# A change to a kernel

A Trainium2 kernel in Tile. Each change is traced through the code before it is run; then its result is given, and at the end why.

## The inputs

The reference program's inputs, by name, type and shape:

~~~text
x: float32 [8, 256, 256]
ctx_2048: float32 [8, 77, 512]
mask_BxS2_ik0: int32 [8, 77]
g_xattn: float32 [2]
g_ffn: float32 [2]
L0_xattn_b: float32 [1]
L0_ffn_gate_w: float32 [64, 256]
L0_ffn_gate_bias: float32 [64]
L0_ffn_Wg: float32 [64, 176, 256]
L0_ffn_Wu: float32 [64, 176, 256]
L0_ffn_Wd: float32 [64, 256, 176]
L0_ffn_Sg: float32 [352, 256]
L0_ffn_Su: float32 [352, 256]
L0_ffn_Sd: float32 [256, 352]
L1_xattn_w_qkv: float32 [768, 256]
L1_xattn_w_proj: float32 [256, 256]
L1_xattn_b_proj: float32 [256]
L1_ffn_norm_w: float32 [256]
L1_ffn_w1: float32 [1024, 256]
L1_ffn_w3: float32 [1024, 256]
L1_ffn_w2: float32 [256, 1024]
L1_ffn_gate_w: float32 [8, 256]
L1_ffn_a1: float32 [8, 16, 256]
L1_ffn_b1: float32 [8, 1024, 16]
L1_ffn_a3: float32 [8, 16, 256]
L1_ffn_b3: float32 [8, 1024, 16]
L1_ffn_a2: float32 [8, 16, 1024]
L1_ffn_b2: float32 [8, 256, 16]
~~~

## The kernel

This version passes the check below. Parts that the changes do not touch are left out, as marked.

~~~python
import numpy as np
from contextlib import ExitStack
import concourse.bass as bass
import concourse.tile as tile
from concourse import mybir
from concourse.masks import make_identity
from concourse._compat import with_exitstack
F32 = mybir.dt.float32
F32R = mybir.dt.float32r
BF = mybir.dt.bfloat16
F16 = mybir.dt.float16
I32 = mybir.dt.int32
AF = mybir.ActivationFunctionType
ALU = mybir.AluOpType
AX = mybir.AxisListType
PSUM = bass.MemoryType.PSUM
P = 128
B, S, D = 8, 256, 256
T = B * S
NT = T // P
KC = 77
KP = 78
# ... lines 23 to 30 stand in the diff
class K:
    pass
def consts(k):
    nc, cp = k.nc, k.cpool
    k.identf = cp.tile([P, P], F32, name="identf")
    make_identity(nc, k.identf)
    k.identb = cp.tile([P, P], BF, name="identb")
    nc.vector.tensor_copy(k.identb, k.identf)
    k.onesb = cp.tile([P, P], BF, name="onesb")
    nc.vector.memset(k.onesb, 1.0)
# ... lines 41 to 54 stand in the diff
    k.negh = cp.tile([P, 2], F32, name="negh")
    nc.vector.memset(k.negh, -0.5)
    k.ones64 = cp.tile([P, E], F32, name="ones64")
    nc.vector.memset(k.ones64, 1.0)
    g = cp.tile([P, 4], F32, name="g")
    nc.sync.dma_start(g[:, 0:2], k.gx.partition_broadcast(P))
    nc.sync.dma_start(g[:, 2:4], k.gf.partition_broadcast(P))
    k.tg = cp.tile([P, 4], F32, name="tg")
    nc.scalar.activation(k.tg, g, AF.Tanh)
    k.bb = cp.tile([P, 1], F32, name="bb")
    nc.sync.dma_start(k.bb, k.b0.partition_broadcast(P))
def lnstats(k, xt, pool, n=2):
    nc = k.nc
    st = pool.tile([P, n, 6], F32, name="lnst")
    mv = pool.tile([P, n, 2], F32, name="lnmv")
    for j in range(n):
        nc.vector.bn_stats(st[:, j, :], xt[:, j, :])
    for j in range(n):
        nc.vector.bn_aggr(mv[:, j, :], st[:, j, :])
    ve = pool.tile([P, n], F32, name="lnve")
    nc.vector.tensor_scalar(ve, mv[:, :, 1], 1e-5, None, ALU.add)
# ... lines 76 to 78 left out
def phase1(k, tc):
    nc = k.nc
    with ExitStack() as ctx:
        wp = ctx.enter_context(tc.tile_pool(name="p1w", bufs=1))
        sp = ctx.enter_context(tc.tile_pool(name="p1s", bufs=4))
        bp = ctx.enter_context(tc.tile_pool(name="p1b", bufs=2))
        psS = ctx.enter_context(tc.tile_pool(name="psS", bufs=2, space=PSUM))
        psP = ctx.enter_context(tc.tile_pool(name="psP", bufs=1, space=PSUM))
        psO = ctx.enter_context(tc.tile_pool(name="psO", bufs=1, space=PSUM))
        psT = ctx.enter_context(tc.tile_pool(name="psT", bufs=1, space=PSUM))
        kbd = wp.tile([P, B, 2, 4 * KC], F32, name="kbd")
        nc.gpsimd.memset(kbd, 0.0)
        vaug = wp.tile([KC, B, 8, 33], F32, name="vaug")
        nc.gpsimd.memset(vaug[:, :, :, 32:33].rearrange("p b h o -> p (b h o)"), 1.0)
        mski = wp.tile([1, B, KC], I32, name="mski")
        mskb = wp.tile([1, B, 4, KC], BF, name="mskb")
        gw = wp.tile([P, 2, E], F32, name="gw")
        gbias = wp.tile([P, E], F32, name="gbias")
        nc.sync.dma_start(mski, k.mask.rearrange("(o b) q -> o b q", o=1))
        for j in range(2):
            nc.vector.tensor_scalar(mskb[:, :, j, :], mski, 1.0, 1e30, ALU.subtract, ALU.mult)
        nc.vector.tensor_copy(mskb[:, :, 2:4, :], mskb[:, :, 0:2, :])
        def loads(b):
            nc.sync.dma_start(k.x1[:, 2 * b:2 * b + 2, :], k.x[b * S:(b + 1) * S, :].rearrange("(n p) d -> p n d", p=P))
# ... lines 103 to 112 left out
        scq = wp.tile([P, 2, 4, E], F32, name="scq")
        gsx = wp.tile([P, 4, 16], F32, name="gsx")
# ... lines 115 to 119 left out
        def attn(b):
            xt = k.x1[:, 2 * b:2 * b + 2, :]
            mv, rs = lnstats(k, xt, sp)
            rss = sp.tile([P, 2], F32, name="rss")
            nc.vector.tensor_scalar(rss, rs, SC0, None, ALU.mult)
            h = bp.tile([P, 2, D], F32, name="h0")
            for j in range(2):
                nc.vector.tensor_scalar(h[:, j, :], xt[:, j, :], mv[:, j, 0:1], rss[:, j:j + 1],
                                        ALU.subtract, ALU.mult)
            tp = psT.tile([P, 2, S], F32, name="tp")
            for c in range(2):
                for j in range(2):
                    nc.tensor.transpose(tp[:, c, j * P:(j + 1) * P], h[:, j, c * P:(c + 1) * P], k.identf)
            qT = bp.tile([P, 2, S], F32, name="qT")
            nc.scalar.copy(qT, tp)
            for j in range(2):
                sps = psS.tile([P, 2, 512], F32, name="sps")
                for c in range(2):
                    nc.tensor.matmul(sps[:, c, 0:308], k.onesb[0:1, :],
# ... lines 139 to 142 left out
                nm = sp.tile([P, 2, 4], F32, name="nm")
                nc.vector.tensor_reduce(nm, sv, AX.X, ALU.max)
                nmb = sp.tile([P, 2, 4], F32, name="nmb")
                nc.vector.tensor_scalar(nmb, nm, k.bb, -1.0, ALU.add, ALU.mult)
                ex = bp.tile([P, 2, 4, KC], F32, name="ex")
                nc.vector.scalar_tensor_tensor(ex, sv, k.bb, nmb.unsqueeze(3).to_broadcast([P, 2, 4, KC]),
                                               ALU.add, ALU.add)
                ee = bp.tile([P, 8, KC], F32, name="ee")
                nc.scalar.activation(ee, ex.rearrange("p c h q -> p (c h) q"), AF.Exp)
                pt = psP.tile([KC, 8, P], F32, name="pt")
                for hh in range(8):
                    nc.tensor.transpose(pt[:, hh, :], ee[:, hh, :], k.identf)
# ... lines 155 to 163 left out
                nc.vector.tensor_scalar(rg, rc, k.tg[:, 0:1], None, ALU.mult)
                on = bp.tile([P, 8, 32], F32, name="on")
                nc.vector.tensor_tensor(on, o[:, :, 0:32], rg.unsqueeze(2).to_broadcast([P, 8, 32]), ALU.mult)
                nc.gpsimd.tensor_tensor(xt[:, j, :], on.rearrange("p h d -> p (h d)"), xt[:, j, :], ALU.add)
        def router(b):
            xt = k.x1[:, 2 * b:2 * b + 2, :]
            mv, rs = lnstats(k, xt, sp)
            h = bp.tile([P, 2, D], F32, name="h1")
            for j in range(2):
                nc.vector.tensor_scalar(h[:, j, :], xt[:, j, :], mv[:, j, 0:1], rs[:, j:j + 1],
                                        ALU.subtract, ALU.mult)
            nc.sync.dma_start(k.hd[b * S:(b + 1) * S, :].rearrange("(n p) d -> p n d", p=P), h)
            tp = psT.tile([P, 2, S], F32, name="tp")
            for c in range(2):
                for j in range(2):
                    nc.tensor.transpose(tp[:, c, j * P:(j + 1) * P], h[:, j, c * P:(c + 1) * P], k.identf)
            nc.scalar.copy(k.hT[:, :, b * S:(b + 1) * S], tp)
            lg = psO.tile([P, 2, E], F32, name="o")
            for j in range(2):
                for c in range(2):
                    nc.tensor.matmul(lg[:, j, :], k.hT[:, c, b * S + j * P: b * S + (j + 1) * P], gw[:, c, :],
# ... lines 185 to 188 left out
        def select(q):
            sc = scq[:, q % 2]
            nc.vector.tensor_scalar(sc, sc, 1.0, None, ALU.add)
            scr = bp.tile([P, 4, E], F32, name="scr")
            nc.vector.reciprocal(scr, sc)
            sf = bp.tile([P, 4, E], F32, name="sf")
            nc.vector.tensor_tensor(sf, scr, gbias.unsqueeze(1).to_broadcast([P, 4, E]), ALU.add)
# ... lines 196 to 212 left out
            nc.vector.tensor_tensor(gsx[:, :, 0:8], M1.rearrange("p (t g) o -> p t (g o)", t=4),
                                    m1.rearrange("p (t g) o -> p t (g o)", t=4), ALU.add)
# ... lines 215 to 221 left out
            mk = bp.tile([P, 4, E], F32, name="mk")
            nc.vector.tensor_tensor(mk.rearrange("p t (g a) -> p (t g) a", a=8),
                                    sf.rearrange("p t (g a) -> p (t g) a", a=8),
                                    gm.rearrange("p t g -> p (t g)").unsqueeze(2).to_broadcast([P, 32, 8]), ALU.mult)
            nc.vector.tensor_scalar(mk, mk, 0.0, None, ALU.add)
            rp = bp.tile([P, 4, E], F32, name="rp")
            for j in range(4):
                nc.vector.max(mx[:, j, :], mk[:, j, :])
                nc.vector.match_replace(rp[:, j, :], mx[:, j, :], mk[:, j, :], -3e38)
            sel = k.sel[:, 4 * q:4 * q + 4, :]
            nc.vector.tensor_scalar(sel, rp, -2e38, None, ALU.is_lt)
            nc.vector.tensor_copy(selb[:, 4 * q:4 * q + 4, :], sel)
            ws = bp.tile([P, 4, E], F32, name="ws")
            nc.vector.tensor_tensor(ws, sel, scr, ALU.mult)
            den = sp.tile([P, 4], F32, name="den")
            nc.vector.tensor_reduce(den, ws, AX.X, ALU.add)
            nc.vector.tensor_scalar(den, den, 1e-20, None, ALU.add)
            rd = sp.tile([P, 4], F32, name="rd")
            nc.vector.reciprocal(rd, den)
            nc.vector.tensor_scalar(rd, rd, 2.5, k.tg[:, 2:3], ALU.mult, ALU.mult)
            nc.vector.tensor_tensor(k.w64[:, 4 * q:4 * q + 4, :], ws, rd.unsqueeze(2).to_broadcast([P, 4, E]), ALU.mult)
            rk = psO.tile([P, 4, E], F32, name="o")
            for j in range(4):
                t = 4 * q + j
                nc.tensor.matmul(rk[:, j, :], k.trilt, selb[:, t, :], start=True, stop=False)
                nc.tensor.matmul(rk[:, j, :], k.onesb, cum[:, t, :], start=False, stop=True)
                nc.vector.tensor_tensor(cum[:, t + 1, :], cum[:, t, :], selb[:, t, :], ALU.add)
            nc.scalar.copy(k.rank[:, 4 * q:4 * q + 4, :], rk)
        for b in range(B):
            attn(b)
            if b >= 1:
                router(b - 1)
            if b >= 2 and b % 2 == 0:
                select(b // 2 - 1)
        router(B - 1)
        select(3)
def dispatch(k, tc):
    nc = k.nc
    with ExitStack() as ctx:
        sp = ctx.enter_context(tc.tile_pool(name="ds", bufs=1))
        op = ctx.enter_context(tc.tile_pool(name="do", bufs=4))
        ps = ctx.enter_context(tc.tile_pool(name="dps", bufs=1, space=PSUM))
# ... lines 264 to 295 stand in the diff
        for t in range(NT):
            nc.vector.max(k.v8[:, t, :], pe[:, t, :])
        nc.vector.tensor_scalar(k.posi, k.v8, -1.0, None, ALU.add)
        hi = sp.tile([P, NT, 8], I32, name="hi")
        lo = sp.tile([P, NT, 8], I32, name="lo")
        nc.vector.tensor_single_scalar(hi, k.posi, 7, ALU.arith_shift_right)
        nc.vector.tensor_single_scalar(lo, k.posi, 127, ALU.bitwise_and)
        hif = sp.tile([P, NT, 8], F32, name="hif")
        lof = sp.tile([P, NT, 8], F32, name="lof")
        nc.vector.tensor_copy(hif, hi)
        nc.vector.tensor_copy(lof, lo)
        ip = ps.tile([P, NSP], F32, name="ip")
# ... lines 308 to 314 stand in the diff
                nc.tensor.matmul(ip, bt, a, start=(t == 0 and j == 0), stop=(t == NT - 1 and j == 7))
        nc.vector.tensor_copy(k.idx, ip)
SCH = [(0, 118), (118, 118), (236, 116)]
def shared(k, tc):
    nc = k.nc
    with ExitStack() as ctx:
        wp = ctx.enter_context(tc.tile_pool(name="shw", bufs=1))
        bp = ctx.enter_context(tc.tile_pool(name="shb", bufs=2))
        ps = ctx.enter_context(tc.tile_pool(name="shps", bufs=1, space=PSUM))
        sgu = wp.tile([P, 2, 2, SI], F32, name="sgu")
        nc.sync.dma_start(sgu[:, :, 0, :], k.sgT.rearrange("(c p) i -> p c i", p=P))
        nc.sync.dma_start(sgu[:, :, 1, :], k.suT.rearrange("(c p) i -> p c i", p=P))
        sd = wp.tile([118, 3, D], F32, name="sd")
        for m, (o, n) in enumerate(SCH):
            nc.sync.dma_start(sd[0:n, m, :], k.sdT[o:o + n, :])
        for gq in range(4):
            at = bp.tile([118, 3, 512], F32, name="at")
            for m, (o, n) in enumerate(SCH):
                gp = ps.tile([118, 512], F32, name="gp")
                up = ps.tile([118, 512], F32, name="up")
                for w, pt in ((0, gp), (1, up)):
                    for c in range(2):
                        nc.tensor.matmul(pt[0:n, :], sgu[:, c, w, o:o + n], k.hT[:, c, gq * 512:(gq + 1) * 512],
                                         start=(c == 0), stop=(c == 1))
                sg = bp.tile([118, 512], F32, name="sg")
                nc.scalar.activation(sg[0:n, :], gp[0:n, :], AF.Silu)
                nc.vector.tensor_tensor(at[0:n, m, :], sg[0:n, :], up[0:n, :], ALU.mult)
            for j in range(4):
                yp = ps.tile([P, D], F32, name="yp")
                for m, (o, n) in enumerate(SCH):
# ... lines 345 to 397 stand in the diff
        for t in range(NT):
            for j in range(8):
                junk = jp.tile([P, E], F32, name="junk")
                nc.vector.scalar_tensor_tensor(junk, k.pe[:, t, :], k.v8[:, t, j:j + 1], k.w64[:, t, :],
                                               ALU.is_equal, ALU.mult, accum_out=k.wk[:, t, j:j + 1])
def split(k, hi, lo, src, sc=1.0, eng='act'):
    nc = k.nc
    if eng == 'act':
        nc.scalar.activation(hi, src, AF.Copy, scale=sc)
    else:
        nc.vector.tensor_scalar(hi, src, sc, None, ALU.mult)
    if sc == 1.0:
        nc.vector.tensor_tensor(lo, src, hi.bitcast(F32), ALU.subtract)
    else:
        nc.vector.scalar_tensor_tensor(lo, src, sc, hi.bitcast(F32), ALU.mult, ALU.subtract)
def mm3(k, out, lh, ll, rh, rl, start, stop, **kw):
    mm = k.nc.tensor.matmul
# ... lines 415 to 417 left out
def attn1(k, tc):
    nc = k.nc
    with ExitStack() as ctx:
        wp = ctx.enter_context(tc.tile_pool(name="aw", bufs=1))
        sp = ctx.enter_context(tc.tile_pool(name="as", bufs=4))
        bp = ctx.enter_context(tc.tile_pool(name="ab", bufs=2))
        yp = ctx.enter_context(tc.tile_pool(name="ay", bufs=4))
        dp = ctx.enter_context(tc.tile_pool(name="ad", bufs=2, space=bass.MemoryType.DRAM))
        psM = ctx.enter_context(tc.tile_pool(name="aM", bufs=2, space=PSUM))
        psS = ctx.enter_context(tc.tile_pool(name="aS", bufs=2, space=PSUM))
        psT = ctx.enter_context(tc.tile_pool(name="aT", bufs=2, space=PSUM))
        psC = ctx.enter_context(tc.tile_pool(name="aC", bufs=1, space=PSUM))
        psV = ctx.enter_context(tc.tile_pool(name="aV", bufs=1, space=PSUM))
        bpr = wp.tile([P, D], F32, name="bpr")
        nc.sync.dma_start(bpr, k.bproj.partition_broadcast(P))
        nc.vector.tensor_scalar(bpr, bpr, k.tg[:, 1:2], None, ALU.mult)
        wqh = wp.tile([P, 2, 768], F32R, name="wqh")
        wql = wp.tile([P, 2, 768], F32R, name="wql")
        wph = wp.tile([P, 2, D], F32R, name="wph")
        wpl = wp.tile([P, 2, D], F32R, name="wpl")
        for c in range(2):
# ... lines 439 to 441 left out
            split(k, wqh[:, c, 0:512], wql[:, c, 0:512], s1)
# ... lines 443 to 445 left out
            split(k, wqh[:, c, 512:768], wql[:, c, 512:768], s2[:, 0:256])
            split(k, wph[:, c, :], wpl[:, c, :], s2[:, 256:512])
        gw1 = wp.tile([P, 2, 8], F32, name="gw1")
        nc.sync.dma_start(gw1, k.gate1T.rearrange("(c p) e -> p c e", p=P))
        nw = wp.tile([P, 2], F32, name="nw")
        nc.sync.dma_start(nw, k.normw.rearrange("(c p) -> p c", p=P))
        io8 = wp.tile([P, 8], F32, name="io8")
        nc.vector.tensor_copy(io8, k.iota[:, 0:8])
        NB3 = 3
        kTs, qTs, vas, vcs = [], [], [], []
        for i in range(NB3):
            a = wp.tile([P, 8, KP + S], F32R, name=f"kT{i}")
            for o in (32, 96):
                nc.vector.tensor_copy(a[o:o + 32].rearrange("p a b -> p (a b)"),
                                      k.onesb[o:o + 32, 0:1].to_broadcast([32, 8 * (KP + S)]))
            kTs.append(a)
            a = wp.tile([P, 8, S], F32R, name=f"qT{i}")
            qTs.append(a)
            a = wp.tile([P, 2, 16, 32], F32, name=f"va{i}")
            nc.gpsimd.memset(a, 0.0)
            nc.gpsimd.memset(a[:, :, :, 16:17], 1.0)
            vas.append(a)
            a = wp.tile([KC, 16, 32], F32, name=f"vc{i}")
            nc.gpsimd.memset(a, 0.0)
            nc.gpsimd.memset(a[:, :, 16:17], 1.0)
            vcs.append(a)
        st = {}
        def combine(b):
            for t in (2 * b, 2 * b + 1):
                for j in range(8):
                    yg = yp.tile([P, D], F32, name="yg")
                    nc.gpsimd.indirect_dma_start(out=yg, out_offset=None, in_=k.yd,
                                                 in_offset=bass.IndirectOffsetOnAxis(ap=k.posi[:, t, j:j + 1], axis=0))
                    nc.vector.scalar_tensor_tensor(k.x1[:, t, :], yg, k.wk[:, t, j:j + 1], k.x1[:, t, :],
                                                   ALU.mult, ALU.add)
        def spread(dst, hi, lo, n, nm, order):
            dr = dp.tile([2, P, n], F32, name="sp" + nm)
# ... lines 483 to 489 left out
        def prep(b):
            i = b % NB3
            xt = k.x1[:, 2 * b:2 * b + 2, :]
            h = bp.tile([P, 2, D], F32, name="h")
            hh = bp.tile([P, 2, S], F32R, name="hh", bufs=1)
            hl = bp.tile([P, 2, S], F32R, name="hl", bufs=1)
            kh = bp.tile([P, 2, KP + S], F32R, name="kh", bufs=1)
# ... lines 497 to 499 left out
            def p0():
# ... lines 501 to 509 left out
            def p1():
                tp = psM.tile([P, 2, S], F32, name="m")
# ... lines 512 to 533 left out
            def p4():
                m = psM.tile([P, 2, 256], F32, name="m")
                for j in range(2):
                    for c in range(2):
                        js = slice(j * P, (j + 1) * P)
# ... lines 539 to 599 left out
        def fin(b):
# ... lines 601 to 640 left out
            def f1():
                tp = psM.tile([P, 2, S], F32, name="m")
# ... lines 643 to 648 left out
            ex = bp.tile([P, 2, 2, 8, 16], BF, name="fex")
            def f2():
# ... lines 651 to 667 left out
                ix = sp.tile([P, 2, 8], mybir.dt.uint32, name="fix")
# ... lines 669 to 728 left out
def ffn1(k, tc):
    nc = k.nc
    FC = 8
    with ExitStack() as ctx:
        wp = ctx.enter_context(tc.tile_pool(name="fwp", bufs=1))
        bp = ctx.enter_context(tc.tile_pool(name="fb", bufs=2))
        gp = ctx.enter_context(tc.tile_pool(name="fg", bufs=1))
        psh = ctx.enter_context(tc.tile_pool(name="fh", bufs=2, space=PSUM))
        pso = ctx.enter_context(tc.tile_pool(name="fo", bufs=1, space=PSUM))
        psq = ctx.enter_context(tc.tile_pool(name="fqp", bufs=1, space=PSUM))
        wh = wp.tile([P, FC, 1152], F32R, name="wh")
        wl = wp.tile([P, FC, 1152], F32R, name="wl")
# ... lines 741 to 744 left out
        for g in range(4):
# ... lines 746 to 753 left out
            for i in range(2):
                rp = psh.tile([P, 512], F32, name="h1")
# ... lines 756 to 775 left out
            def base(f):
                fs = slice(f * P, (f + 1) * P)
                if g == 0:
                    split(k, wh[:, f, :], wl[:, f, :], k.fw[f][0])
                    if f + 2 < FC:
                        k.fw.append(ffn1_weights(k, f + 2))
                hp = [psh.tile([P, 512], F32, name=f"h{1 + 2 * i}") for i in range(2)]
                for i in range(2):
                    for c in range(2):
                        o = slice(i * 256 + c * P, i * 256 + (c + 1) * P)
                        mm3(k, hp[i], wh[:, f, o], wl[:, f, o], th[:, c, :], tl[:, c, :],
                            start=(c == 0), stop=False)
                st[f] = hp, []
            def lora(f, kk):
                fs = slice(f * P, (f + 1) * P)
                hp, aw = st[f]
                for i in range(2):
                    o = slice(512 + i * P, 640 + i * P)
                    mm3(k, hp[i], wh[:, f, o], wl[:, f, o], rmh[:, i, kk, :], rml[:, i, kk, :],
                        start=False, stop=True, skip_group_check=(kk == 1))
                s = bp.tile([P, 512], F32, name="s")
                nc.scalar.activation(s, hp[0], AF.Silu)
                a = bp.tile([P, 512], F32, name="a")
                nc.vector.tensor_tensor(a, s, hp[1], ALU.mult)
                awk = bp.tile([P, 512], F32, name="aw", bufs=3)
                nc.gpsimd.tensor_tensor(awk, a, wb[:, kk, :], ALU.mult)
                h_ = bp.tile([P, 512], F32R, name=f"ah{kk}", bufs=2 - kk)
                l_ = bp.tile([P, 512], F32R, name=f"al{kk}", bufs=2 - kk)
                split(k, h_, l_, awk)
                aw.append((awk, h_, l_))
            def down(f):
                hp, aw = st[f]
                at = bp.tile([P, 512], F32, name="at", bufs=1)
                nc.vector.tensor_tensor(at, aw[0][0], aw[1][0], ALU.add)
                ath = bp.tile([P, 512], F32R, name="ath", bufs=1)
                atl = bp.tile([P, 512], F32R, name="atl", bufs=1)
                split(k, ath, atl, at)
                for kk in range(2):
                    mm3(k, q[kk], wh[:, f, 1024:1152], wl[:, f, 1024:1152], aw[kk][1], aw[kk][2],
                        start=(f == 0), stop=(f == FC - 1))
                for j in range(4):
                    js = slice(j * P, (j + 1) * P)
                    mm3(k, op_[:, j, :], ath[:, js], atl[:, js], wh[:, f, 768:1024], wl[:, f, 768:1024],
                        start=(f == 0 and j % 2 == 0), stop=False, skip_group_check=True)
            base(0)
            lora(0, 0)
            for f in range(FC):
                if f + 1 < FC:
                    base(f + 1)
# ... lines 825 to 827 left out
                down(f)
            qm = [bp.tile([P, 512], F32, name="s") for i in range(2)]
            for kk in range(2):
                nc.vector.scalar_tensor_tensor(qm[kk], q[kk], 2.0, k.mk[:, kk, sl], ALU.mult, ALU.mult)
            qt = bp.tile([P, 512], F32, name="aw", bufs=3)
            nc.vector.tensor_tensor(qt, qm[0], qm[1], ALU.add)
            qh = gp.tile([P, 512], F32R, name="qh", bufs=1)
            ql = gp.tile([P, 512], F32R, name="ql", bufs=1)
            split(k, qh, ql, qt)
            y = gp.tile([P, 4, D], F32, name="y")
            for j in range(4):
                js = slice(j * P, (j + 1) * P)
                mm3(k, op_[:, j, :], qh[:, js], ql[:, js], uh[:, 512:768], ul[:, 512:768], start=False, stop=True, skip_group_check=True)
                nc.vector.scalar_tensor_tensor(y[:, j, :], op_[:, j, :], k.tg[:, 3:4], k.x1[:, 4 * g + j, :], ALU.mult, ALU.add)
            nc.sync.dma_start(k.out[sl, :].rearrange("(n p) d -> p n d", p=P), y)
def ffn1_weights(k, f):
    nc = k.nc
    t = k.fwp.tile([P, 1152], F32, name="fst")
    fs = slice(f * P, (f + 1) * P)
# ... lines 847 to 855 left out
    for i, an in enumerate(('a1T', 'a3T')):
        nc.sync.dma_start(u[:, i * 256:i * 256 + 256].rearrange("p (c f) -> p c f", c=2),
                          getattr(k, an).rearrange("(c p) f -> p c f", p=P))
    nc.sync.dma_start(u[:, 512:768], k.b2c)
    return t, u
def body(ctx, tc, aps, out, dbg=None, upto=9):
    k = K()
    nc = k.nc = tc.nc
    k.out = out
    for n, a in aps.items():
        setattr(k, n, a)
    k.cpool = ctx.enter_context(tc.tile_pool(name="cpool", bufs=1))
    k.dpool = ctx.enter_context(tc.tile_pool(name="dpool", bufs=1, space=bass.MemoryType.DRAM))
    pp = ctx.enter_context(tc.tile_pool(name="persist", bufs=1))
    consts(k)
    k.x1 = pp.tile([P, NT, D], F32, name="x1")
    k.v8 = pp.tile([P, NT, 8], F32, name="v8")
# ... lines 873 to 880 stand in the diff
        k.selb = rp.tile([P, NT, E], BF, name="selb")
# ... lines 882 to 890 stand in the diff
        experts(k, tc)
    k.mk = pp.tile([P, 2, T], BF, name="mk")
    k.wn = pp.tile([P, NT, 2], F32, name="wn")
    k.ts = pp.tile([P, 2, T], F32, name="ts")
    k.fwp = ctx.enter_context(tc.tile_pool(name="fweights", bufs=2))
    k.fw = [ffn1_weights(k, f) for f in range(2)]
    attn1(k, tc)
    if dbg:
        for n, ap in dbg.items():
            nc.sync.dma_start(ap, getattr(k, n))
    ffn1(k, tc)
def prep(i):
    c = np.ascontiguousarray
    f = lambda n: np.asarray(i[n])
    ctx = f('ctx_2048')
    d = {
        'x': f('x').reshape(T, D),
        'kT': ctx[:, :, :256].transpose(0, 2, 1),
        'v': ctx[:, :, 256:],
        'mask': f('mask_BxS2_ik0'),
        'gx': f('g_xattn'), 'gf': f('g_ffn'), 'b0': f('L0_xattn_b'),
        'gateT': f('L0_ffn_gate_w').T, 'gb': f('L0_ffn_gate_bias'),
    }
    wgu = np.concatenate([f('L0_ffn_Wg'), f('L0_ffn_Wu')], 1)
    d['wguT'] = wgu.transpose(0, 2, 1).reshape(E, 2, P, 2 * EI).transpose(0, 2, 1, 3)
    d['wdT'] = f('L0_ffn_Wd').transpose(0, 2, 1).reshape(E, 2, EH, D).transpose(0, 2, 1, 3)
    d['sgT'], d['suT'], d['sdT'] = f('L0_ffn_Sg').T, f('L0_ffn_Su').T, f('L0_ffn_Sd').T
# ... lines 918 to 921 left out
    d['wqkvT'] = np.concatenate([w[:256][perm], w[256:512][perm], w[512:]], 0).T
    d['wprojT'], d['bproj'] = f('L1_xattn_w_proj').T, f('L1_xattn_b_proj')
    d['gate1T'], d['normw'] = f('L1_ffn_gate_w').T, f('L1_ffn_norm_w')
    d['w1T'], d['w3T'], d['w2T'] = f('L1_ffn_w1').T, f('L1_ffn_w3').T, f('L1_ffn_w2').T
    d['a1T'], d['a3T'] = f('L1_ffn_a1').reshape(P, D).T, f('L1_ffn_a3').reshape(P, D).T
    d['b1c'], d['b3c'] = [f(n).transpose(0, 2, 1).reshape(P, 1024) for n in ('L1_ffn_b1', 'L1_ffn_b3')]
    d['a2T'] = f('L1_ffn_a2').reshape(P, 1024).T
    d['b2c'] = f('L1_ffn_b2').transpose(0, 2, 1).reshape(P, D)
    return {n: c(a) for n, a in d.items()}
@with_exitstack
def tile_program(ctx: ExitStack, tc: tile.TileContext, aps, out):
    body(ctx, tc, aps, out)
def kernel(**inputs):
# ... lines 935 to 938 left out
    aps = {n: nc.dram_tensor("in_" + n, a.shape, mybir.dt.from_np(a.dtype), kind="ExternalInput").ap()
           for n, a in arrays.items()}
    out = nc.dram_tensor("out_0", (T, D), F32, kind="ExternalOutput").ap()
    with tile.TileContext(nc, schedule_with_timeline_sim=True) as tc:
        tile_program(tc, aps, out)
    r = run_bass_kernel_spmd(nc, [{"in_" + n: a for n, a in arrays.items()}], core_ids=[0])
    return r.results[0]["out_0"].reshape(B, S, D)
~~~

## The check

Each version is built for the chip and then run in the instruction-level simulator with its race detector on. The run must end, and the outputs must be finite and agree with the reference within bounds. A version can fail by a data race, a semaphore race, a deadlock, NaN or inf, wrong values, a read of memory that it has not written, or a refusal by the build. The simulator fills memory that was never written with NaN and refuses most reads of bytes that still belong to an earlier tile. Tile gives a tile its slot at its first write; tiles of one tag take their slots in the order in which the code first writes them, while other ready work may be reordered; a deadlock over slots is found when the kernel is built. The race detector takes semaphore waits and drains, with what follows from them, as order. Queue order serves between TensorE's matmuls and transposes, except in the row-tile case below; on another engine it does not order a compute instruction's write after an earlier compute instruction's read, whatever the distance. It also counts as data races, when nothing orders them, two engines on one PSUM bank and 32-partition quadrant, reads included; two matmuls from different row tiles of one tiling mode into one bank and quadrant; and two Pool instructions in which different Q7 cores both read or both write the same 16 partitions, the cores being counted from each operand's start partition. A wait on an engine's compute instruction covers its earlier compute instructions. Most reads of SBUF or PSUM bytes last written under another tensor's name are refused, padding included.

## Change 1, to the kernel above

~~~diff
--- before.py
+++ after.py
@@ -23,8 +23,11 @@
 E, EI, TOPK = 64, 176, 8
 EH = EI // 2
 SI = 352
-NSLOT = (T * TOPK + E * (P - 1)) // P
-NSP = 192
+U = 4
+NIT = ((T * TOPK + E * (P - 1)) // P + U - 1) // U
+NSP = (NIT + 1) * U
+EW = 4 * EI + 2 * D
+RH, RL = 4, 6
 SC0 = 32 ** -0.5
 def bc(ap, shape):
     return ap.to_broadcast(shape)
@@ -41,14 +44,9 @@
     k.trilt = cp.tile([P, P], BF, name="trilt")
     nc.gpsimd.affine_select(out=k.trilt, in_=k.onesb, pattern=[[1, P]], compare_op=ALU.is_gt,
                             fill=0.0, base=0, channel_multiplier=-1)
-    k.triinc = cp.tile([P, P], BF, name="triinc")
-    nc.gpsimd.affine_select(out=k.triinc, in_=k.onesb, pattern=[[1, P]], compare_op=ALU.is_ge,
-                            fill=0.0, base=0, channel_multiplier=-1)
-    k.iota = cp.tile([P, NSP], F16, name="iota")
-    nc.gpsimd.iota(k.iota, pattern=[[1, NSP]], base=0, channel_multiplier=0,
+    k.iota = cp.tile([P, NSP + U], F16, name="iota")
+    nc.gpsimd.iota(k.iota, pattern=[[1, NSP + U]], base=0, channel_multiplier=0,
                    allow_small_or_imprecise_dtypes=True)
-    k.iotaf = cp.tile([P, NSP], F32, name="iotaf")
-    nc.vector.tensor_copy(k.iotaf, k.iota)
     k.tokid = cp.tile([P, NT], F32, name="tokid")
     nc.gpsimd.iota(k.tokid, pattern=[[P, NT]], base=0, channel_multiplier=1,
                    allow_small_or_imprecise_dtypes=True)
@@ -264,32 +262,25 @@
         cend = k.cum[:, NT, :]
         cnt = ps.tile([P, E], F32, name="cnt")
         nc.tensor.matmul(cnt, k.onesb, cend, start=True, stop=True)
-        cntc = ps.tile([E, 1], F32, name="cntc")
-        nc.tensor.matmul(cntc, cend, k.onesb[:, 0:1], start=True, stop=True)
         nbi = sp.tile([P, E], I32, name="nbi")
         nc.vector.tensor_scalar(nbi, cnt, 127.0, None, ALU.add)
         nc.vector.tensor_single_scalar(nbi, nbi, 7, ALU.arith_shift_right)
+        nc.vector.tensor_single_scalar(nbi, nbi, 1, ALU.max)
         nbf = sp.tile([P, E], F32, name="nbf")
         nc.vector.tensor_copy(nbf, nbi)
         inc = sp.tile([P, E], F32, name="inc")
         nc.vector.tensor_tensor_scan(inc, k.ones64, nbf, 0.0, ALU.mult, ALU.add)
         bs = sp.tile([P, E], F32, name="bs")
         nc.vector.tensor_tensor(bs, inc, nbf, ALU.subtract)
-        nc.vector.tensor_scalar(bs, bs, 128.0, 1.0, ALU.mult, ALU.add)
-        nci = sp.tile([E, 1], I32, name="nci")
-        nc.vector.tensor_scalar(nci, cntc, 127.0, None, ALU.add)
-        nc.vector.tensor_single_scalar(nci, nci, 7, ALU.arith_shift_right)
-        ncb = sp.tile([E, 1], BF, name="ncb")
-        nc.vector.tensor_copy(ncb, nci)
-        icp = ps.tile([E, 1], F32, name="icp")
-        nc.tensor.matmul(icp, k.triinc[0:E, 0:E], ncb, start=True, stop=True)
-        ics = sp.tile([E, 1], F32, name="ics")
-        nc.vector.tensor_copy(ics, icp)
-        cmp_ = sp.tile([E, NSP], BF, name="cmp")
-        nc.vector.tensor_scalar(cmp_, k.iotaf[0:E, :], ics, None, ALU.is_ge)
-        erow = ps.tile([1, NSP], F32, name="erow")
-        nc.tensor.matmul(erow, k.onesb[0:E, 0:1], cmp_, start=True, stop=True)
-        nc.vector.tensor_scalar(k.erow, erow, 63.0, None, ALU.min)
+        nc.vector.tensor_scalar(bs, bs, 128.0, 1.0 + U * P, ALU.mult, ALU.add)
+        tot = sp.tile([1, 2], I32, name="tot")
+        nc.vector.tensor_copy(tot[:, 0:1], inc[0:1, E - 1:E])
+        nc.vector.tensor_scalar(tot[:, 1:2], inc[0:1, E - 1:E], U - 1.0, None, ALU.add)
+        nc.vector.tensor_single_scalar(k.nit, tot[:, 1:2], 2, ALU.arith_shift_right)
+        nc.vector.tensor_single_scalar(tot[:, 1:2], k.nit, 2, ALU.arith_shift_left)
+        nc.vector.tensor_tensor(tot[:, 1:2], tot[:, 1:2], tot[:, 0:1], ALU.subtract)
+        nc.vector.tensor_copy(k.nb, nbi[0:1, :])
+        nc.vector.tensor_tensor(k.nb[:, E - 1:E], nbi[0:1, E - 1:E], tot[:, 1:2], ALU.add)
         pe = k.pe
         nc.vector.tensor_tensor(pe, k.rank, bs.unsqueeze(1).to_broadcast([P, NT, E]), ALU.add)
         nc.vector.tensor_tensor(pe, pe, k.sel, ALU.mult)
@@ -308,7 +299,7 @@
         for t in range(NT):
             for j in range(8):
                 a = op.tile([P, NSP], F16, name="oa")
-                nc.vector.tensor_scalar(a, k.iota, hif[:, t, j:j + 1], None, ALU.is_equal)
+                nc.vector.tensor_scalar(a, k.iota[:, U:], hif[:, t, j:j + 1], None, ALU.is_equal)
                 bt = op.tile([P, P], F16, name="ob")
                 nc.vector.tensor_scalar(bt, k.iota[:, 0:P], lof[:, t, j:j + 1], k.tokid[:, t:t + 1],
                                         ALU.is_equal, ALU.mult)
@@ -345,53 +336,275 @@
                     nc.tensor.matmul(yp, at[0:n, m, j * P:(j + 1) * P], sd[0:n, m, :], start=(m == 0), stop=(m == 2))
                 xr = k.x1[:, 4 * gq + j, :]
                 nc.vector.scalar_tensor_tensor(xr, yp, k.tg[:, 2:3], xr, ALU.mult, ALU.add)
+def expert_load(k, x):
+    o = (x % RL) * EW
+    v = k.raw[:, o:o + 4 * EI].rearrange("p (c i) -> p c i", c=2)
+    w = k.raw[0:EH, o + 4 * EI:o + EW].rearrange("p (c i) -> p c i", c=2)
+    return (v, k.wguT[x]), (w, k.wdT[x])
+def expert_parts(x, j):
+    a = j * 2 * EI if j < 2 else 4 * EI + (j - 2) * D
+    n = 2 * EI if j < 2 else D
+    o = (x % RL) * EW
+    return slice(0, P if j < 2 else EH), slice(a, a + n), slice(o + a, o + a + n)
 def experts(k, tc):
     nc = k.nc
     with ExitStack() as ctx:
-        wp = ctx.enter_context(tc.tile_pool(name="ew", bufs=4))
-        xp = ctx.enter_context(tc.tile_pool(name="ex", bufs=4))
-        bp = ctx.enter_context(tc.tile_pool(name="eb", bufs=3))
-        psx = ctx.enter_context(tc.tile_pool(name="epx", bufs=2, space=PSUM))
-        psg = ctx.enter_context(tc.tile_pool(name="epg", bufs=2, space=PSUM))
-        psh = ctx.enter_context(tc.tile_pool(name="eph", bufs=2, space=PSUM))
-        psy = ctx.enter_context(tc.tile_pool(name="epy", bufs=2, space=PSUM))
-        ld = []
-        for i in range(NSLOT):
-            with ExitStack() as c2:
-                if i >= 3:
-                    c2.enter_context(tc.issue_after(ld[i - 3].ins))
-                ev = nc.sync.value_load(k.erow[0:1, i:i + 1], min_val=0, max_val=E - 1)
-            wgu = wp.tile([P, 2, 2 * EI], F32, name="wgu")
-            nc.sync.dma_start(wgu, k.wguT[bass.ds(ev, 1)].rearrange("o p c i -> p (o c) i"))
-            wd = wp.tile([EH, 2, D], F32, name="wd")
-            ld.append(None)
-            ld[i] = nc.sync.dma_start(wd, k.wdT[bass.ds(ev, 1)].rearrange("o p c i -> p (o c) i"))
-            xg = xp.tile([P, D], F32, name="xg")
-            nc.gpsimd.indirect_dma_start(out=xg, out_offset=None, in_=k.hd,
-                                         in_offset=bass.IndirectOffsetOnAxis(ap=k.idx[:, i:i + 1], axis=0))
-            tp = psx.tile([P, 2, P], F32, name="tp")
-            for c in range(2):
-                nc.tensor.transpose(tp[:, c, :], xg[:, c * P:(c + 1) * P], k.identf)
-            xT = bp.tile([P, 2, P], F32, name="xT")
-            nc.vector.tensor_copy(xT, tp)
-            gu = psg.tile([P, 2 * EI], F32, name="gu")
-            for c in range(2):
-                nc.tensor.matmul(gu, xT[:, c, :], wgu[:, c, :], start=(c == 0), stop=(c == 1))
-            sg = bp.tile([P, EI], F32, name="sg")
-            nc.scalar.activation(sg, gu[:, 0:EI], AF.Silu)
-            hh = bp.tile([P, EI], F32, name="hh")
-            nc.vector.tensor_tensor(hh, sg, gu[:, EI:2 * EI], ALU.mult)
-            hp = psh.tile([EH, 2, P], F32, name="hp")
-            for c in range(2):
-                nc.tensor.transpose(hp[:, c, :], hh[:, c * EH:(c + 1) * EH], k.identf)
-            hs = bp.tile([EH, 2, P], F32, name="hs")
-            nc.vector.tensor_copy(hs, hp)
-            yp = psy.tile([P, D], F32, name="yp")
-            for c in range(2):
-                nc.tensor.matmul(yp, hs[:, c, :], wd[:, c, :], start=(c == 0), stop=(c == 1))
-            ys = bp.tile([P, D], F32, name="ys")
-            nc.scalar.copy(ys, yp)
-            nc.scalar.dma_start(k.yd[i * P:(i + 1) * P, :], ys)
+        s = ctx.enter_context(tc.tile_pool(name="ex", bufs=1))
+        p = ctx.enter_context(tc.tile_pool(name="exp", bufs=1, space=PSUM))
+        wh, wl, raw = k.wh, k.wl, k.raw
+        xg = s.tile([P, U * D], F32, name="xg")
+        ys = s.tile([P, U * D], F32, name="ys")
+        ix = s.tile([P, U], I32, name="ix")
+        xs = s.tile([P, D], F32, name="xs")
+        xh = s.tile([P, 2, P], F32R, name="xh")
+        xl = s.tile([P, 2, P], F32R, name="xl")
+        sg = s.tile([P, EI], F32, name="sg")
+        hm = s.tile([P, EI], F32, name="hm")
+        hh = s.tile([EH, 2, P], F32R, name="hh")
+        hl = s.tile([EH, 2, P], F32R, name="hl")
+        dum = s.tile([P, 1], F32, name="dum")
+        tp = p.tile([P, 2, P], F32, name="tp")
+        gu = [p.tile([P, 2 * EI], F32, name=f"gu{i}") for i in range(3)]
+        hp = p.tile([EH, 2, P], F32, name="hp")
+        yp = p.tile([P, D], F32, name="yp")
+        nc.vector.memset(hm, 0.0)
+        nc.vector.memset(yp, 0.0)
+        nc.gpsimd.memset(ys, 0.0)
+        start = dict(pt=2, pg=3, ph=3, pd=4, as_=4, ax=3, ac=2, ah=4, ay=5, vm=4, vx=3, vh=4, xr=1, yr=3)
+        S = {n: tc.alloc_semaphore("e_" + n) for n in list(start) + ["wa", "wv", "ix", "jp"]}
+        sgu = [tc.alloc_semaphore(f"e_gu{i}") for i in range(RL)]
+        swd = [tc.alloc_semaphore(f"e_wd{i}") for i in range(RL)]
+        sx = [tc.alloc_semaphore(f"e_x{i}") for i in range(U)]
+        sy = [tc.alloc_semaphore(f"e_y{i}") for i in range(2)]
+        def counter(e, c):
+            v = e.alloc_register("slot")
+            e.reg_mov(v, c)
+            return v, lambda: e.reg_add(v, v, 1)
+        def nest(e, first, rest, end=None, second=None, only=None):
+            n = {}
+            def load(x):
+                r = [e.alloc_register(f"n{x + i}") for i in range(8)]
+                e.reg_load(r, k.nb[0:1, x:x + 8])
+                for i in range(8):
+                    n[x + i] = e.snap(r[i], donate=True, min_val=1, max_val=T // P + U - 1)
+            load(0)
+            for x in range(E):
+                first(x, x % 2)
+                if x % 8 == 7 and x + 1 < E:
+                    load(x + 1)
+                if end:
+                    end(max(x - 1, 0))
+                with e.If(n[x] > 1):
+                    (second or rest)(x, 2)
+                    with e.If(n[x] > 2):
+                        with e.Fori(2, n[x], 2) as i:
+                            if end:
+                                end(x)
+                            rest(x, x % 2)
+                            with e.If(n[x] > i + 1):
+                                if end:
+                                    end(x)
+                                rest(x, 2)
+                    if end:
+                        end(x)
+                if only:
+                    with e.Else():
+                        only(x)
+        with tc.tile_critical(), nc.Block() as block:
+            @block.sync
+            def _(e):
+                for n, c in start.items():
+                    e.sem_inc(S[n], c)
+                for x in range(RL, E):
+                    if x >= RL + 2:
+                        e.wait_ge(S["wv"], x - RL - 1)
+                    for (o, i), q in zip(expert_load(k, x), (sgu, swd)):
+                        e.dma_start(o, i).then_inc(q[x % RL], 16)
+            @block.gpsimd
+            def _(e):
+                n = e.value_load(k.nit[0:1, 0:1], min_val=1, max_val=NIT)
+                def gather(u):
+                    e.indirect_dma_start(out=xg[:, u * D:(u + 1) * D], out_offset=None, in_=k.hd,
+                                         in_offset=bass.IndirectOffsetOnAxis(ap=ix[:, u:u + 1], axis=0)).then_inc(sx[u], 16)
+                def ready(u, c):
+                    e.wait_ge(sx[u], c)
+                    e.sem_inc(S["xr"], 1)
+                def store(row, h, c):
+                    e.wait_ge(S["ay"], c)
+                    e.sem_inc(S["jp"], 1)
+                    e.dma_start(k.yd[bass.ds(row, 2 * P), :].rearrange("(n p) d -> p n d", p=P),
+                                ys[:, h * 2 * D:(h + 1) * 2 * D].rearrange("p (n d) -> p n d", n=2)).then_inc(sy[h], 16)
+                def stored(h, c):
+                    e.wait_ge(sy[h], c)
+                    e.sem_inc(S["yr"], 2)
+                e.tensor_copy(ix, k.idx[:, 0:U]).then_inc(S["ix"], 1)
+                e.wait_ge(S["ix"], 1)
+                for u in range(U):
+                    gather(u)
+                store(0, 1, 1)
+                ready(0, 16)
+                with e.Fori(0, n, 1) as t:
+                    c = e.snap(t * 16 + 16)
+                    for u in range(U):
+                        if u < U - 1:
+                            ready(u + 1, c)
+                        e.tensor_copy(ix[:, u:u + 1], k.idx[:, bass.ds(t * U + U + u, 1)]).then_inc(S["ix"], 1)
+                        e.wait_ge(S["ix"], t * U + u + 2)
+                        if u == 1:
+                            stored(1, c)
+                            store(t * U * P, 0, t * U + 5)
+                        if u == 3:
+                            stored(0, c)
+                            store(t * U * P + 2 * P, 1, t * U + 7)
+                        e.wait_ge(S["ac"], t * U + u + 3)
+                        e.sem_inc(S["jp"], 1)
+                        gather(u)
+                    ready(0, c + 16)
+                for u in range(1, U):
+                    ready(u, n * 16 + 16)
+                stored(1, n * 16 + 16)
+                store(n * U * P, 0, n * U + 5)
+                store(n * U * P + 2 * P, 1, n * U + 7)
+                stored(0, n * 16 + 16)
+                stored(1, n * 16 + 32)
+            @block.tensor
+            def _(e):
+                v, step = counter(e, 4)
+                def rows():
+                    for c in range(2):
+                        i = e.transpose(tp[:, c, :], xs[:, c * P:(c + 1) * P], k.identf)
+                    i.then_inc(S["pt"], 1)
+                def hidden():
+                    e.wait_ge(S["vm"], v)
+                    for c in range(2):
+                        i = e.transpose(hp[:, c, :], hm[:, c * EH:(c + 1) * EH], k.identf)
+                    i.then_inc(S["ph"], 1)
+                def down(x):
+                    h = [wh[x % RH][0:EH, 4 * EI + c * D:4 * EI + (c + 1) * D] for c in range(2)]
+                    l = [wl[x % RH][0:EH, 4 * EI + c * D:4 * EI + (c + 1) * D] for c in range(2)]
+                    e.wait_ge(S["ah"], v)
+                    for c in range(2):
+                        e.matmul(yp, hh[:, c, :], h[c], start=(c == 0), stop=False)
+                        e.matmul(yp, hh[:, c, :], l[c], start=False, stop=False)
+                    e.wait_ge(S["vh"], v)
+                    for c in range(2):
+                        i = e.matmul(yp, hl[:, c, :], h[c], start=False, stop=(c == 1))
+                    i.then_inc(S["pd"], 1)
+                def slot(x, q):
+                    h = [wh[x % RH][:, c * 2 * EI:(c + 1) * 2 * EI] for c in range(2)]
+                    l = [wl[x % RH][:, c * 2 * EI:(c + 1) * 2 * EI] for c in range(2)]
+                    e.wait_ge(S["ax"], v)
+                    for c in range(2):
+                        e.matmul(gu[q], xh[:, c, :], h[c], start=(c == 0), stop=False)
+                    hidden()
+                    e.wait_ge(S["vx"], v)
+                    for c in range(2):
+                        e.matmul(gu[q], xh[:, c, :], l[c], start=False, stop=False)
+                    for c in range(2):
+                        i = e.matmul(gu[q], xl[:, c, :], h[c], start=False, stop=(c == 1))
+                    i.then_inc(S["pg"], 1)
+                    e.wait_ge(S["ay"], v)
+                    e.wait_ge(S["ac"], v)
+                    rows()
+                    step()
+                e.wait_ge(S["ac"], 3)
+                rows()
+                nest(e, slot, slot, down)
+                hidden()
+                e.wait_ge(S["ay"], v)
+                step()
+                down(E - 1)
+            @block.scalar
+            def _(e):
+                v, step = counter(e, 4)
+                ro = e.alloc_register("ring")
+                e.reg_mov(ro, 2 * D)
+                e.activation(dum, k.identf[:, 0:1], AF.Silu)
+                def part(x, j):
+                    if x >= E:
+                        return
+                    if x >= RL and j % 2 == 0:
+                        e.wait_ge((sgu if j == 0 else swd)[x % RL], 16 * (x // RL))
+                    r, a, b = expert_parts(x, j)
+                    e.activation(wh[x % RH][r, a], raw[r, b], AF.Copy).then_inc(S["wa"], 1)
+                def split_rows(c):
+                    e.wait_ge(S["pt"], c)
+                    e.activation(xh, tp, AF.Copy).then_inc(S["ax"], 1)
+                def take_rows(c, at):
+                    e.wait_ge(S["xr"], c)
+                    e.activation(xs, xg[:, at], AF.Copy).then_inc(S["ac"], 1)
+                def put_y(at):
+                    e.wait_ge(S["pd"], v)
+                    e.wait_ge(S["yr"], v)
+                    e.activation(ys[:, at], yp, AF.Copy).then_inc(S["ay"], 1)
+                def split_hidden():
+                    e.wait_ge(S["ph"], v)
+                    e.activation(hh, hp, AF.Copy).then_inc(S["ah"], 1)
+                def place():
+                    return bass.ds(e.snap(ro, min_val=0, max_val=(U - 1) * D), D)
+                def bump():
+                    step()
+                    e.reg_add(ro, ro, D)
+                    e.reg_alu(ro, ro, U * D - 1, ALU.bitwise_and)
+                def slot(x, q, p0=None, p1=None):
+                    at = place()
+                    put_y(at)
+                    split_hidden()
+                    if p0:
+                        part(*p0)
+                    e.wait_ge(S["pg"], v)
+                    e.activation(sg, gu[q][:, 0:EI], AF.Silu).then_inc(S["as_"], 1)
+                    split_rows(v)
+                    take_rows(v, at)
+                    bump()
+                    if p1:
+                        part(*p1)
+                def only(x):
+                    part(x + 2, 2)
+                    part(x + 2, 3)
+                take_rows(2, slice(0, D))
+                split_rows(3)
+                take_rows(3, slice(D, 2 * D))
+                nest(e, lambda x, q: slot(x, q, (x + 2, 0), (x + 2, 1)), slot,
+                     second=lambda x, q: slot(x, q, (x + 2, 2), (x + 2, 3)), only=only)
+                put_y(place())
+                split_hidden()
+                bump()
+                put_y(place())
+            @block.vector
+            def _(e):
+                v, step = counter(e, 5)
+                def part(x, j):
+                    if x < 2 or x >= E:
+                        return
+                    e.wait_ge(S["wa"], 4 * (x - 2) + j + 1)
+                    r, a, b = expert_parts(x, j)
+                    i = e.tensor_tensor(wl[x % RH][r, a], raw[r, b], wh[x % RH].bitcast(F32)[r, a], ALU.subtract)
+                    if j == 3:
+                        i.then_inc(S["wv"], 1)
+                def split_rows(c):
+                    e.wait_ge(S["ax"], c)
+                    e.tensor_tensor(xl, tp, xh.bitcast(F32), ALU.subtract).then_inc(S["vx"], 1)
+                def split_hidden():
+                    e.wait_ge(S["ah"], v)
+                    e.tensor_tensor(hl, hp, hh.bitcast(F32), ALU.subtract).then_inc(S["vh"], 1)
+                def slot(x, q, p0=None, p1=None):
+                    split_hidden()
+                    e.wait_ge(S["as_"], v)
+                    e.tensor_tensor(hm, sg, gu[q][:, EI:2 * EI], ALU.mult).then_inc(S["vm"], 1)
+                    split_rows(v)
+                    if p0:
+                        part(*p0)
+                    if p1:
+                        part(*p1)
+                    step()
+                def only(x):
+                    part(x + 2, 1)
+                    part(x + 2, 2)
+                split_rows(4)
+                nest(e, lambda x, q: slot(x, q, (x + 1, 3), (x + 2, 0)), slot,
+                     second=lambda x, q: slot(x, q, (x + 2, 1), (x + 2, 2)), only=only)
+                split_hidden()
 def route_weights(k, tc):
     nc = k.nc
     with tc.tile_pool(name="rw", bufs=2) as jp:
@@ -873,8 +1086,9 @@
     k.posi = pp.tile([P, NT, 8], I32, name="posi")
     k.wk = pp.tile([P, NT, 8], F32, name="wk")
     k.hd = k.dpool.tile([T, D], F32, name="hd")
-    k.yd = k.dpool.tile([NSLOT * P, D], F32, name="yd")
-    with tc.tile_pool(name="route", bufs=1) as rp:
+    k.yd = k.dpool.tile([(NIT + 1) * U * P, D], F32, name="yd")
+    with ExitStack() as c2:
+        rp = c2.enter_context(tc.tile_pool(name="route", bufs=1))
         k.hT = rp.tile([P, 2, T], F32, name="hT")
         k.w64 = rp.tile([P, NT, E], F32, name="w64")
         k.sel = rp.tile([P, NT, E], F32, name="sel")
@@ -882,9 +1096,22 @@
         k.cum = rp.tile([P, NT + 1, E], BF, name="cum")
         k.rank = rp.tile([P, NT, E], F32, name="rank")
         k.pe = rp.tile([P, NT, E], F32, name="pe")
-        k.erow = rp.tile([1, NSP], I32, name="erow")
+        k.nb = rp.tile([1, E], I32, name="nb")
+        k.nit = rp.tile([1, 1], I32, name="nit")
         k.idx = rp.tile([P, NSP], I32, name="idx")
+        ew = c2.enter_context(tc.tile_pool(name="ew", bufs=1))
+        k.raw = ew.tile([P, RL * EW], F32, name="raw")
         phase1(k, tc)
+        for x in range(RL):
+            for o, i in expert_load(k, x):
+                nc.sync.dma_start(o, i)
+        ew = c2.enter_context(tc.tile_pool(name="ew2", bufs=1))
+        k.wh = [ew.tile([P, EW], F32R, name=f"wh{i}") for i in range(RH)]
+        k.wl = [ew.tile([P, EW], F32R, name=f"wl{i}") for i in range(RH)]
+        for x in range(2):
+            for j in range(4):
+                r, a, b = expert_parts(x, j)
+                split(k, k.wh[x][r, a], k.wl[x][r, a], k.raw[r, b])
         dispatch(k, tc)
         route_weights(k, tc)
         shared(k, tc)
~~~

### Trace

**1. Hunks.**
- Constants: `NIT` = (191+3)//4 = 48, `NSP` = 196, `EW` = 1216, `RH` = 4, `RL` = 6.
- `consts`: `triinc` and `iotaf` go; `iota` has 200 columns.
- `dispatch`: `nbi` is at least 1; `bs` is shifted by 512 rows; `k.nit` and `k.nb` replace `erow`.
- One-hot: `a` compares against `k.iota[:, U:]`.
- `experts`: a hand-synchronised critical block on five engines. PSUM holds `tp`, `gu0..2`, `hp`, `yp`; the semaphores are `S`, `sgu`, `swd`, `sx`, `sy`.
- `body`: `yd` has 196×128 rows; `raw`, `wh`, `wl` are new; experts 0–5 are preloaded and 0–1 pre-split.

**2. Indices.** `posi` = rank + 128·block + 512, so `hi` = block+4. Column c of `iota[:, 4:]` holds c+4, so `idx` column = block. The padding 4·`nit` − total goes to expert 63, at most 16+3 = 19, which is `max_val`. The last `idx` column read is 47·4+4+3 = 195 < 196. The last store ends at row 196·128, the size of `yd`. Unfilled `idx` entries are 0 and gather row 0. Uses of `iotaf` or `triinc` in left-out lines cannot be checked.

**3. Space and operands.** PSUM takes 6 of 8 banks. `raw` is 29,184 B and `wh`+`wl` are 38,912 B per partition; the total cannot be formed. Pool touches only SBUF and DRAM. Each DVE subtract or multiply has at most one PSUM input. `hm`, `yp`, `ys` are memset before their first reads. Parts 2–3 read `raw[0:88]`, which `expert_load` writes.

**4. Loop shape.** Each `first`, `second` or `rest` is followed by one `end`. Let N = 4n be the number of slots. The `gu` index runs x%2, 2, x%2, …, then (x+1)%2, so neighbouring slots never share a bank. Slot s+2 can reuse the bank of slot s. `hidden()` in slot s+1 waits `vm` ≥ s+5, the DVE read of slot s, which itself waited `as_`.

**5. Compute handoffs in slot s** (PE and ACT v = s+4, DVE v = s+5).
- `tp`: PE rewrites it after `ax` ≥ v and `vx` ≥ v (start 3 plus the prologue = 4 at s = 0).
- `xs`: ACT rewrites it after `pt` ≥ v; PE reads it after `ac` ≥ v.
- `hp`: the preceding `down` waited `ah` and `vh`.
- `yp`: `down` waits `ah` ≥ s+5, which follows `put_y` on ACT, and a wait covers earlier instructions.
- `sg`: ACT has waited `ph`, which follows `vm`.
- `hm`: DVE has waited `ah`, which follows `ph`.

ACT and DVE never read one bank unordered, since DVE waits `ax`, `ah` or `as_` first.

**6. Rings.** Slot s takes block s+2 from ring place (s+2)%4 after `xr` ≥ s+4, that is 1 plus s+3 readies. It puts block s−2 at the same place of `ys`. `gather(u)` on trip t waits `ac` ≥ 4t+u+3, the take of block 4t+u. The store of half 0 waits `ay` ≥ 4t+5, the put of slot 4t−1, block 4t−3; rows 4t·128 match the +4 shift. Slot 0 needs `yr` ≥ 4, reached at 5 after the first store; slot 2 needs 6, reached at 7 after `stored(0, 16)`. The two stores to rows 0–255 are separated by `stored(1, c)`. `ix[:, u]` is rewritten after `ready(u)` has waited on its gather.

**7. Tail.** `yr` = N+3 after the loop and N+5 after `stored(1, …)`. `ph` reaches N+4, `pd` N+5 and `ay` N+7, and each meets its last wait. On trip t = 1, u = 3 waits `ac` ≥ 10, slot 5, whose block 7 was readied at u = 2. No wait cycle appears.

**8. Weights.** `wa` ≥ 4(x−2)+j+1 matches ACT's order of parts. Expert y's part 3 raises `wv` to y−1, so load x waits x−7, the end of expert x−6, which holds the same `raw` place. ACT overwrites `wh[(x+2)%4]` after `pd` ≥ v, later than `down(x-2)`. DVE's `wl` parts precede the `vx` or `vh` increment that PE waits on before reading them. The next DMA on `sgu[x%6]` is issued behind `wv`, after ACT's wait.

**9. Start values.** Are SP's `e.sem_inc(S[n], c)` ordered with the other producer of each semaphore? The dict order ends `ay, vm, vx, vh, xr, yr`. Pool's only link to SP before its first increments is `store(0, 1, 1)`, which waits `ay` ≥ 1. ACT cannot raise `ay` yet, so that wait is unambiguous. It covers SP up to `ay`, but not `xr`, three increments further on.

**10. The wait on `xr`.** Pool runs `ready(0, 16)`, +1, then on trip 0 at u = 0 `ready(1, c)`, +1. Between them and before them it waits only on `ay`, `sx` and `ix`. Its first `ac` wait comes after both. ACT's `take_rows(2, slice(0, D))` waits `xr` ≥ 2. SP's 1 with Pool's first increment meets it; Pool's first and second meet it too, without SP's. Nothing orders SP's `xr` increment against Pool's two. The Trainium skill, "DMA: Bandwidth & Descriptors", describes the same arithmetic for DMAs: a later increment can fill a count meant for an earlier one. The data is safe either way, since ring place 0 has landed, but the wait is one that different increments can meet.

**11. The others.** `yr` ≥ 4 could be met by two Pool increments. The second, `stored(0, c)` at u = 3, follows `ac` ≥ 5, which follows that very wait, so it is closed. The starts of `vm`, `vx`, `vh` reach PE and DVE only through the `xr` wait, so they hang on step 10.

**12. Forecast.** Data handoffs, bounds and counts close on printed lines. The one open fault is the `xr` ≥ 2 wait, ACT's first wait in the block; the missing order holds on every schedule. Lesser risks are register use in `nest` and the rows of `yd` left unwritten when n < 48, which `posi` never names. A semaphore race is expected; a pass follows only if the detector accepts the two unordered producers of `xr`.

Verdict before the run: it fails with a semaphore race (chance of passing: 36 in 100).

### Result

The version failed with a semaphore race.

~~~text
SemaphoreRace: Pool (I-3016) increments semaphore 112:e_xr from 2 to 3 and is not ordered after Activation (I-10630)'s wait for it >= 2, which can be met by SP (I-2802) (incremented it to 1) and also by this update: on hardware the wait may pass after either.
~~~

## Trying a fix

Steps 9 and 10 found this: the message's SP (I-2802) is the start to 1, Activation (I-10630) is `take_rows(2, ...)`, and Pool (I-3016), 2 to 3, is `ready(1, c)`. Raising `ay` last lets Pool's first wait cover every start value.

~~~diff
--- before.py
+++ after.py
@@ -371,5 +371,5 @@
         nc.vector.memset(yp, 0.0)
         nc.gpsimd.memset(ys, 0.0)
-        start = dict(pt=2, pg=3, ph=3, pd=4, as_=4, ax=3, ac=2, ah=4, ay=5, vm=4, vx=3, vh=4, xr=1, yr=3)
+        start = dict(pt=2, pg=3, ph=3, pd=4, as_=4, ax=3, ac=2, ah=4, vm=4, vx=3, vh=4, xr=1, yr=3, ay=5)
         S = {n: tc.alloc_semaphore("e_" + n) for n in list(start) + ["wa", "wv", "ix", "jp"]}
         sgu = [tc.alloc_semaphore(f"e_gu{i}") for i in range(RL)]
~~~

Pool's `ay` >= 1 now follows all of SP's starts, so both Pool increments of `xr` follow the one the wait counted. ACT, PE and DVE inherit that order through `xr`, `ac` and `ax`. ACT's own first `ay` needs `yr` >= 4, which Pool gives later, so it cannot meet Pool's `ay` >= 1; SP's starts stand behind no wait and meet it, so no cycle arises. Counts and space stay the same. The remaining risk is a second fault in the rings or weights that the early stop hid. Chance of passing: 77 in 100.

The patched version passed the check.

The run confirms that the order of the starts was the only fault the check met; nothing was run on a chip. The patch cures it: SP's start of `xr` is now ordered before Pool's increments. "Pool's first wait" is false: `e.wait_ge(S["ix"], 1)` comes earlier, and the covering wait is the one in `store(0, 1, 1)`. That store now waits for five more of SP's increments.

## Why change 1 failed

An increment that a wait did not count and that could meet it in place of a counted one must be ordered after that wait or after the increments that it counted; the message and the rules of semaphore waits give this. The earlier kernel left every semaphore to Tile.

By the code only the checker objects: in either order a count of 2 includes `ready(0, 16)`, which waited `sx[0]` ≥ 16, and a late start value only delays later waits.

The trace in hindsight. The forecast was right. Step 10 decided it, naming the semaphore, the wait and both producers.

Step 9, "three increments further on": `xr` is the fourth after `ay` (`vm`, `vx`, `vh`, `xr`).

Step 11, "only through the `xr` wait": PE's first `hidden()` waits `vm` ≥ 4, which SP's start value meets directly.

The result settles the doubt of step 12: the detector refuses the two unordered producers. The register use in `nest` and the unwritten rows of `yd`, its lesser risks, are the same in the patched version, which passed. That pass also settles for this check what steps 2 and 3 left open, the left-out lines and the space total.

To carry over. When hand-written synchronisation gives a counting semaphore a start value from one engine and its increments from another, check for each wait whether the producer's increments alone can reach the threshold. If they can, order the increment that reaches it after that wait or after the start value.
